# A change to a kernel

A Trainium2 kernel in Tile for eight cores. Each change is traced through the code before it is run; then its result is given, and at the end why.

## The reference

~~~python
import numpy as np
import jax
import jax.numpy as jnp
def _softmax(x, axis=-1):
    return jax.nn.softmax(x, axis=axis)
def _gelu(x):
    return jax.nn.gelu(x, approximate=True)
def _silu(x):
    return jax.nn.silu(x)
def _sigmoid(x):
    return jax.nn.sigmoid(x)
def _layernorm(x, axis=-1, eps=1e-5):
    m = jnp.mean(x, axis=axis, keepdims=True)
    v = jnp.var(x, axis=axis, keepdims=True)
    return (x - m) / jnp.sqrt(v + eps)
def _scatter_add(tgt, idx, src, axis=0):
    return tgt.at[idx].add(src)
def _segment_sum(src, seg, n):
    return jax.ops.segment_sum(src, seg, n)
kernel_name = 'mk_adj_preln_d2_adj_512_1dd73d'
def setup_float32(seed: int = 0):
    np.random.seed(seed)
    _w = jnp.asarray
    def _rec_inputs():
        import jax
        import jax.numpy as jnp
        _gk = jax.random.key(0)
        x = -0.0005207 + 1.001 * jax.random.normal(jax.random.fold_in(_gk, 1), (128, 128, 512), jnp.float32)
        _a = jax.random.bernoulli(jax.random.fold_in(_gk, 2), 0.0625, (128, 128, 128))
        _a = jnp.logical_or(_a, jnp.eye(128, dtype=bool))
        _af = _a.astype(jnp.float32)
        adj = _af
        return x, adj
    x, adj = _rec_inputs()
    def _L0_gnn_setup():
        import jax, jax.numpy as jnp
        import numpy as np
        N = 4096
        F_IN = 512
        UNITS = 64
        HEADS = 8
        NEG_BIG = -10000000000.0
        key = jax.random.key(0)
        ks = jax.random.split(key, 7)
        X = jax.random.normal(ks[0], (1, N, F_IN), dtype=jnp.float32)
        A = (jax.random.uniform(ks[1], (1, N, N)) < 0.008).astype(jnp.float32)
        A = jnp.maximum(A, jnp.eye(N, dtype=jnp.float32)[None])
        glorot = lambda k, shp: jax.random.uniform(k, shp, jnp.float32, -1.0, 1.0) * jnp.sqrt(6.0 / (shp[-2] + shp[-1]))
        W = glorot(ks[2], (HEADS, F_IN, UNITS))
        b = jnp.zeros((HEADS, UNITS), dtype=jnp.float32)
        a_self = glorot(ks[3], (HEADS, UNITS, 1))[..., 0]
        a_neigh = glorot(ks[4], (HEADS, UNITS, 1))[..., 0]
        return {'X': X, 'A': A, 'W': W, 'b': b, 'a_self': a_self, 'a_neigh': a_neigh}
    _L0_gnn_all = _L0_gnn_setup()
    _L0_gnn_in = {k: v for k, v in _L0_gnn_all.items() if k in ('W', 'b', 'a_self', 'a_neigh', )}
    del _L0_gnn_all
    def _L1_gnn_setup():
        import jax, jax.numpy as jnp
        import numpy as np
        EPS_LN = 1e-05
        def hypergraph_conv(x, adj, W, b):
            N, C, _ = adj.shape
            H = (adj != 0).astype(x.dtype)
            w = adj.reshape(N, -1)[:, :C]
            xw = jnp.einsum('ncd,hd->nch', x, W)
            Dn = jnp.einsum('nce,ne->nc', H, w)
            Dn = jnp.where(Dn > 0, 1.0 / Dn, 0.0)
            Be = H.sum(axis=1)
            Be = jnp.where(Be > 0, 1.0 / Be, 0.0)
            m = Be[:, :, None] * jnp.einsum('nce,nch->neh', H, xw)
            out = Dn[:, :, None] * jnp.einsum('nce,neh->nch', H, m)
            return out + b
        def layer_norm(x, g, b):
            mu = jnp.mean(x, axis=-1, keepdims=True)
            var = jnp.var(x, axis=-1, keepdims=True)
            return (x - mu) * jax.lax.rsqrt(var + EPS_LN) * g + b
        key = jax.random.key(0)
        ks = jax.random.split(key, 4)
        N, C, Din, Dh, Dout = (16, 1024, 512, 1024, 512)
        x = jax.random.normal(ks[0], (N, C, Din), dtype=jnp.float32)
        adj = jax.random.uniform(ks[1], (N, C, C), dtype=jnp.float32, minval=0.1, maxval=1.0)
        W1 = jax.random.normal(ks[2], (Dh, Din), dtype=jnp.float32) * (1.0 / np.sqrt(Din))
        b1 = jnp.zeros((Dh,), dtype=jnp.float32)
        gamma = jnp.ones((Dh,), dtype=jnp.float32)
        beta = jnp.zeros((Dh,), dtype=jnp.float32)
        W2 = jax.random.normal(ks[3], (Dout, Dh), dtype=jnp.float32) * (1.0 / np.sqrt(Dh))
        b2 = jnp.zeros((Dout,), dtype=jnp.float32)
        return {'x': x, 'adj': adj, 'W1': W1, 'b1': b1, 'gamma': gamma, 'beta': beta, 'W2': W2, 'b2': b2}
    _L1_gnn_all = _L1_gnn_setup()
    _L1_gnn_in = {k: v for k, v in _L1_gnn_all.items() if k in ('W1', 'b1', 'gamma', 'beta', 'W2', 'b2', )}
    del _L1_gnn_all
    return {
        "x": x,
        "adj": adj,
        "L0_gnn_W": _L0_gnn_in["W"],
        "L0_gnn_b": _L0_gnn_in["b"],
        "L0_gnn_a_self": _L0_gnn_in["a_self"],
        "L0_gnn_a_neigh": _L0_gnn_in["a_neigh"],
        "L1_gnn_W1": _L1_gnn_in["W1"],
        "L1_gnn_b1": _L1_gnn_in["b1"],
        "L1_gnn_gamma": _L1_gnn_in["gamma"],
        "L1_gnn_beta": _L1_gnn_in["beta"],
        "L1_gnn_W2": _L1_gnn_in["W2"],
        "L1_gnn_b2": _L1_gnn_in["b2"],
    }
def reference_float32(x, adj, L0_gnn_W, L0_gnn_b, L0_gnn_a_self, L0_gnn_a_neigh, L1_gnn_W1, L1_gnn_b1, L1_gnn_gamma, L1_gnn_beta, L1_gnn_W2, L1_gnn_b2):
    import jax
    import jax.numpy as jnp
    def _L0_gnn_ref(X, A, W, b, a_self, a_neigh):
        import jax, jax.numpy as jnp
        import numpy as np
        N = 4096
        F_IN = 512
        UNITS = 64
        HEADS = 8
        NEG_BIG = -10000000000.0
        feats = jnp.einsum('bnf,hfu->bhnu', X, W)
        e_self = jnp.einsum('bhnu,hu->bhn', feats, a_self)
        e_neigh = jnp.einsum('bhnu,hu->bhn', feats, a_neigh)
        dense = e_self[..., :, None] + e_neigh[..., None, :]
        dense = jax.nn.leaky_relu(dense, negative_slope=0.2)
        dense = dense + NEG_BIG * (1.0 - A[:, None, :, :])
        att = jax.nn.softmax(dense, axis=-1)
        out = jnp.einsum('bhij,bhju->bhiu', att, feats) + b[None, :, None, :]
        out = out.transpose(0, 2, 1, 3).reshape(X.shape[0], X.shape[1], HEADS * UNITS)
        return jax.nn.relu(out)
    def _L1_gnn_ref(x, adj, W1, b1, gamma, beta, W2, b2):
        import jax, jax.numpy as jnp
        import numpy as np
        EPS_LN = 1e-05
        def hypergraph_conv(x, adj, W, b):
            N, C, _ = adj.shape
            H = (adj != 0).astype(x.dtype)
            w = adj.reshape(N, -1)[:, :C]
            xw = jnp.einsum('ncd,hd->nch', x, W)
            Dn = jnp.einsum('nce,ne->nc', H, w)
            Dn = jnp.where(Dn > 0, 1.0 / Dn, 0.0)
            Be = H.sum(axis=1)
            Be = jnp.where(Be > 0, 1.0 / Be, 0.0)
            m = Be[:, :, None] * jnp.einsum('nce,nch->neh', H, xw)
            out = Dn[:, :, None] * jnp.einsum('nce,neh->nch', H, m)
            return out + b
        def layer_norm(x, g, b):
            mu = jnp.mean(x, axis=-1, keepdims=True)
            var = jnp.var(x, axis=-1, keepdims=True)
            return (x - mu) * jax.lax.rsqrt(var + EPS_LN) * g + b
        h = jax.nn.relu(hypergraph_conv(x, adj, W1, b1))
        h = layer_norm(h, gamma, beta)
        y = hypergraph_conv(h, adj, W2, b2)
        return y + x
    h = jnp.maximum(_layernorm(x, axis=-1), 0.0)
    x = x + _L0_gnn_ref(h, adj, L0_gnn_W, L0_gnn_b, L0_gnn_a_self, L0_gnn_a_neigh)
    h = jnp.maximum(_layernorm(x, axis=-1), 0.0)
    x = x + _L1_gnn_ref(h, adj, L1_gnn_W1, L1_gnn_b1, L1_gnn_gamma, L1_gnn_beta, L1_gnn_W2, L1_gnn_b2)
    return x
_drawn_inputs = setup_float32
def setup_float32(seed=0):
    import zlib
    import numpy as np
    out = dict(_drawn_inputs(seed))
    spreads = {'L0_gnn_b': (0.0, 0.1),
     'L1_gnn_b1': (0.0, 0.1),
     'L1_gnn_gamma': (1.0, 0.2),
     'L1_gnn_beta': (0.0, 0.1),
     'L1_gnn_b2': (0.0, 0.359)}
    factors = {'L0_gnn_a_self': 3.605}
    for name, (base, spread) in spreads.items():
        noise = np.random.default_rng([zlib.crc32(name.encode()), seed]).standard_normal(out[name].shape)
        drawn = base * np.exp(spread * noise) if base else spread * noise
        out[name] = jnp.asarray(drawn.astype(out[name].dtype))
    for name, factor in factors.items():
        out[name] = (out[name] * factor).astype(out[name].dtype)
    return out
def setup_inputs():
    return {k: jnp.asarray(v).astype(jnp.bfloat16) for k, v in setup_float32(0).items()}
def reference(**inputs):
    out = reference_float32(**{k: v.astype(jnp.float32) for k, v in inputs.items()})
    return jax.tree.map(lambda v: v.astype(jnp.bfloat16), out)
~~~

## The kernel

This version passes the check below. Parts that the changes do not touch are left out, as marked.

~~~python
import random
import concourse.bass as bass
from concourse import mybir
from concourse.libnrt import PhysicalAddress
from concourse.kernels.custom_comms.operand import get_peer_info
F32 = mybir.dt.float32
BF = mybir.dt.bfloat16
ALU = mybir.AluOpType
AF = mybir.ActivationFunctionType
ENG = mybir.EngineType
PSUM = bass.MemoryType.PSUM
DRAM = bass.MemoryType.DRAM
G = 2
NB = 8
NG = 16
NH = 8
U = 64
HB = 22.8
def input_shard_spec():
    sh = ("core_a", "core_b", "hbm")
    return {"x": (sh, None, None), "adj": (sh, None, None), "L1_gnn_W1": (sh, None), "L1_gnn_W2": (sh, None)}
def _chip_core(arm, rank):
    base = arm.logical - arm.logical % 8
    chip = arm.pa.phys - arm.pa.phys % 8
    for q in range(8):
        pa = PhysicalAddress.from_phys(chip + q)
        if pa.to_logical() == base + rank:
            return pa
    raise AssertionError("no such rank")
class Buf:
    def __init__(self, cls):
        self.cls, self.t, self.writers, self.readers, self.left = cls, None, [], [], 0
class Op:
    def __init__(self, i, eng, dur, fn, due, dma, after, alt):
        self.i, self.eng, self.dur, self.fn, self.due, self.dma, self.after = i, eng, dur, fn, due, dma, after
        self.alts = [(eng, dur, fn), *alt]
        self.deps, self.users, self.bufs, self.start, self.end = set(), [], [], None, None
        self.also, self.behind, self.rank = (), (), None
class Plan:
    LAT = 170
    COLD = 62
    def __init__(self, horizon, penalty, seed, spread):
        self.rng, self.spread = random.Random(seed), spread
        self.ops, self.slots, self.due, self.horizon, self.penalty = [], {}, 0, horizon, penalty
    def cls(self, name, tiles):
        self.slots[name] = [(0, t) for t in tiles]
    def buf(self, cls=None, t=None):
        b = Buf(cls)
        b.t = t
        return b
    def op(self, eng, dur, fn, r=(), w=(), dma=0, after=0, alt=()):
        o = Op(len(self.ops), eng, dur, fn, self.due, dma, after, alt)
        for b in r:
            o.deps.update(b.writers)
        for b in w:
            o.deps.update(b.readers)
        for b in r:
            b.readers.append(o)
        for b in w:
            b.writers.append(o)
        o.bufs = list({id(b): b for b in (*r, *w)}.values())
        for b in o.bufs:
            b.left += 1
        o.deps.discard(o)
        self.ops.append(o)
        return o
    def run(self):
# ... lines 68 to 75 left out
        for o in ops:
            o.lst += self.rng.randint(0, self.spread)
            if o.rank is not None:
                o.lst = o.rank
        free, dma_free, dma_ends, order = {}, 0, [], []
        pending = sorted(ops, key=lambda o: (o.lst, o.i))
        while pending:
            best = None
            for o in pending:
                if best is not None and o.lst - self.horizon > best[0][0]:
                    break
                if any(d.end is None for d in o.deps) or any(d.start is None for d in o.behind):
                    continue
                need = {}
                for b in o.bufs:
                    if b.cls and b.t is None:
                        need[b.cls] = need.get(b.cls, 0) + 1
                if any(len(self.slots[c]) < k for c, k in need.items()):
                    continue
                base = max(0, o.lst - self.horizon, *[free.get(e, 0) for e in o.also], *[d.start + d.dur for d in o.behind])
                if o.dma and len(dma_ends) >= 8 and o.eng == "SP":
                    base = max(base, dma_ends[-8])
                for c, k in need.items():
                    base = max(base, sorted(x[0] for x in self.slots[c])[k - 1])
                pick = None
                for eng, dur, fn in o.alts:
                    t = max(base, free.get(eng, 0))
                    cold = self.COLD * dur // 100 if eng == "PE" and t < 15000 else 0
                    for d in o.deps:
                        t = max(t, d.end + (130 if d.eng == eng and not d.dma else self.LAT))
                    if pick is None or t + dur + self.penalty < pick[0] + pick[1]:
                        pick = (t, dur + cold, eng, fn)
                key = (pick[0], o.lst, o.i)
                if best is None or key < best[0]:
                    best = (key, pick, o)
            assert best is not None, "plan is stuck"
            o = best[2]
            t, o.dur, o.eng, o.fn = best[1]
            for b in o.bufs:
                if b.cls and b.t is None:
                    q = self.slots[b.cls]
                    q.sort(key=lambda x: x[0])
                    b.t = q.pop(0)[1]
            o.start = t
            for e in (o.eng, *o.also):
                free[e] = t + o.dur
            if o.dma:
                dma_free = max(t + o.dur + 1400, dma_free) + o.dma
                o.end = dma_free + 500 + o.after
                if o.eng == "SP":
                    dma_ends.append(o.end)
            else:
                o.end = t + o.dur + o.after
            pending.remove(o)
            for b in o.bufs:
                b.left -= 1
                if b.left == 0 and b.cls:
                    end = max(x.end for x in (*b.readers, *b.writers))
                    self.slots[b.cls].append((end + self.LAT, b.t))
            order.append(o)
        order.sort(key=lambda o: (o.start, o.i))
        return order
def kernel(tc, ins, outs):
    nc = tc.nc
    out = outs[0]
    te, ve, se, po, sy = nc.tensor, nc.vector, nc.scalar, nc.gpsimd, nc.sync
    x, adj = ins["x"], ins["adj"]
    W, b0 = ins["L0_gnn_W"], ins["L0_gnn_b"]
    a_s, a_n = ins["L0_gnn_a_self"], ins["L0_gnn_a_neigh"]
    W1, b1 = ins["L1_gnn_W1"], ins["L1_gnn_b1"]
    gam, bet = ins["L1_gnn_gamma"], ins["L1_gnn_beta"]
    W2, b2 = ins["L1_gnn_W2"], ins["L1_gnn_b2"]
    recv = [nc.dram_tensor(f"recv_buf{b}", [8, G if b < NB - 1 else 1, 128, 512], BF, kind="Internal") for b in range(NB + 1)]
    from contextlib import ExitStack
    with ExitStack() as es:
        cp = es.enter_context(tc.tile_pool(name="const", bufs=1))
        dp = es.enter_context(tc.tile_pool(name="dram", bufs=1, space=DRAM))
        pp = es.enter_context(tc.tile_pool(name="psum", bufs=1, space=PSUM))
        START = 10000
        PER = 13000
        HZ = 60000
        PEN = 700
        SEED = 0
        BOOST = 0
        SPREAD = 0
        SEND = 6000
        SPREAD2 = 75.0 ** 2 / 2
        p = Plan(HZ, PEN, SEED, SPREAD)
        op = p.op
        def ring(name, shape, dt, n):
            p.cls(name, [cp.tile(shape, dt, name=f"{name}{i}") for i in range(n)])
        pts = [pp.tile([128, 1024], BF, name=f"pt{i}") for i in range(2)]
        pss = [pp.tile([128, 512], F32, name=f"ps{i}") for i in range(6)]
        p.cls("pt", pts)
        p.cls("ps", pss)
        p.cls("td", [dp.tile([16, 128], BF, name=f"td{i}") for i in range(3)])
        ring("st", [128, 6], F32, 4)
        ring("mv", [128, G, 2], F32, 8)
        ring("ve", [128, G], F32, 8)
        ring("rs", [128, G], F32, 8)
        ring("nm", [128, G], F32, 8)
        ring("hn", [128, 512], BF, 4)
        ring("hT", [128, 4, 128], BF, 8)
        ring("sz", [128, G, NH], F32, 3)
        ring("sd", [128, G, NH], F32, 3)
        ring("sq", [128, G, NH], BF, 8)
        ring("tt", [128, G, NH], BF, 4)
        ring("tT", [16, 128], BF, 3)
        ring("T", [128, G, NH, 128], BF, 5)
        ring("V2", [128, G, NH, U + 1], BF, 8)
        ring("P", [128, NH, 128], BF, 5)
        ring("ri", [128, 4], F32, 4)
        ring("t", [128, 2, 4, 64], BF, 3)
        ring("x1", [128, 512], BF, 10)
        ring("h2", [128, 512], BF, 6)
        ring("mht", [128, 4, G, 128], BF, 3)
        ring("ss", [128, 4, G], F32, 3)
        ring("a2", [128, G, NH], F32, 8)
        ring("sm", [128, G], F32, 3)
        ring("s2", [128, G], F32, 3)
        ring("xw", [128, 512], BF, 4)
        ring("y", [128, G, 512], BF, 4)
        ring("ci", [128, 2, 2, G], F32, 3)
        ring("cz", [128, 2, G], F32, 3)
        ring("HD", [128, G, 128], BF, 2)
        ring("HDT", [128, G, 128], BF, 2)
        junk = cp.tile([128, 128], BF, name="junk")
        ajunk = cp.tile([128, 512], BF, name="ajunk")
        rts = [cp.tile([128, 8, G, 130], BF, name=f"r{i}") for i in range(3)]
        p.cls("r", rts)
        def const(name, shape, dt=BF):
            return p.buf(t=cp.tile(shape, dt, name=name))
        ident, ones, mean1 = const("ident", [128, 128]), const("ones", [128, 128]), const("mean1", [128, 128])
        half, mhalf = const("half", [128, 16], F32), const("mhalf", [128, 4], F32)
        ablk = const("ablk", [128, 4, 16])
        xt = [cp.tile([128, n, 512], BF, name=f"xt{i}") for i, n in enumerate((2, 2, 4, 4, 4))]
        xb = [p.buf(t=xt[0]), p.buf(t=xt[1])] + [p.buf(t=xt[2 + i // 2][:, 2 * (i % 2):2 * (i % 2) + 2, :]) for i in range(6)]
        ht = [cp.tile([128, n, 128], BF, name=f"ht{i}") for i, n in enumerate((2, 14))]
        H = [p.buf(t=ht[0])] + [p.buf(t=ht[1][:, 2 * i:2 * i + 2, :]) for i in range(7)]
        HT = [const(f"HT{b}", [128, G, 128]) for b in range(NB)]
        MT = [const(f"MT{b}", [128, G, 128]) for b in range(NB)]
        rows = const("rows", [32, 128])
        Wsb = const("Wsb", [128, 4, 512])
        WT = [const(f"WT{t}", [128, 512]) for t in range(4)]
        W1l, W2l = const("W1l", [128, 512]), const("W2l", [64, 1024])
        gmr, btr = const("gmr", [64, 1024]), const("btr", [64, 1024])
        w2f, w2g, w2b = const("w2f", [64, 1024], F32), const("w2g", [64, 1024]), const("w2b", [64, 1024])
        msum, bsum = const("msum", [64, 1], F32), const("bsum", [64, 1], F32)
        bcol = const("bcol", [64, 128])
        wmine = const("wmine", [128, 1088])
        wall = const("wall", [128, 8, 1088])
        B0, B2 = const("B0", [128, 512]), const("B2", [128, 512])
        Va, Gb = const("Va", [128, 4, 16]), const("Gb", [128, 16], F32)
        cols = const("cols", [128, 24])
        vpn, vsq, g2 = const("vpn", [128, 4, 16], F32), const("vsq", [128, 4, 16]), const("g2", [128, 16], F32)
        rinit = p.buf()
        p.due = 10 ** 6
        op("POOL", 60, lambda: po.memset(ident.t[:], 0.0), w=[ident])
        op("POOL", 240, lambda: po.affine_select(out=ident.t[:], in_=ident.t[:], compare_op=ALU.not_equal, fill=1.0, base=0,
                                                 pattern=[[-1, 128]], channel_multiplier=1), r=[ident], w=[ident])
        op("DVE", 60, lambda: ve.memset(ones.t[:], 1.0), w=[ones])
        op("DVE", 60, lambda: ve.memset(mean1.t[:], 1.0 / 128), w=[mean1])
        op("DVE", 60, lambda: ve.memset(half.t[:], 0.5), w=[half])
        op("DVE", 60, lambda: ve.memset(mhalf.t[:], -0.5), w=[mhalf])
        op("DVE", 60, lambda: ve.memset(ablk.t[:], 0.0), w=[ablk])
        loads = []
        def load_x(i, first, n):
            o = op("SP", 380, lambda: sy.dma_start(out=xt[i][:], in_=x[first:first + n, :, :].rearrange("g p f -> p g f")),
                   w=xb[first // 2:(first + n) // 2], dma=380 * n)
            o.rank = -5000 + 1000 * first
            loads.append(o)
        def load_h(i, first, n):
            o = op("SP", 380, lambda: sy.dma_start(out=ht[i][:], in_=adj[first:first + n, :, :].rearrange("g p e -> p g e")),
                   w=H[first // 2:(first + n) // 2], dma=185 * n)
            o.rank = -3000 + 1000 * first
            loads.append(o)
        def load_rows(lo, hi, src):
            op("SP", 380, lambda: sy.dma_start(out=rows.t[lo:hi, :], in_=src), w=[rows], dma=30)
# ... lines 254 to 263 left out
        for k in range(4):
            op("SP", 380, lambda k=k: sy.dma_start(out=Wsb.t[:, k, :].rearrange("p (h u) -> p h u", h=NH),
                                                   in_=W[:, k * 128:(k + 1) * 128, :].rearrange("h p u -> p h u")), w=[Wsb], dma=740)
        op("SP", 380, lambda: sy.dma_start(out=B0.t[:], in_=b0[:, :].flatten().partition_broadcast(128)), w=[B0], dma=400)
        op("SP", 380, lambda: sy.dma_start(out=W2l.t[:], in_=W2[:, :]), w=[W2l], dma=400)
        for d, v in ((gmr, gam), (btr, bet)):
            op("SP", 380, lambda d=d, v=v: sy.dma_start(out=d.t[:], in_=v[:].partition_broadcast(64)), w=[d], dma=400)
        op("SP", 380, lambda: sy.dma_start(out=W1l.t[:], in_=W1[:, :]), w=[W1l], dma=400)
        op("SP", 380, lambda: sy.dma_start(out=B2.t[:], in_=b2[:].partition_broadcast(128)), w=[B2], dma=400)
        ps = p.buf("pt")
        op("PE", 66, lambda: te.transpose(ps.t[:, 0:32], rows.t[:], ident.t[0:32, 0:32]), r=[rows, ident], w=[ps])
        def f_ablk(ps=ps):
            ab = ablk.t[:].rearrange("p t c -> p (t c)")
            for h2 in range(2):
                for i in range(2):
                    ve.tensor_copy(ab[64 * h2:64 * h2 + 64, 8 * i + h2::18], ps.t[64 * h2:64 * h2 + 64, 4 * i:4 * i + 4])
            ve.tensor_copy(cols.t[:], ps.t[:, 8:32])
        op("DVE", 400, f_ablk, r=[ps, ablk], w=[ablk, cols])
        def transposes(dst, srcs):
            ps = p.buf("pt")
            def f():
                for k, s in enumerate(srcs[1]):
                    te.transpose(ps.t[:, k * 128:(k + 1) * 128], s(), ident.t[:])
            op("PE", 66 * len(srcs[1]), f, r=[srcs[0], ident], w=[ps])
            n = 128 * len(srcs[1])
            op("ACT", 480, lambda: se.copy(dst[1](), ps.t[:, 0:n]), r=[ps], w=[dst[0]],
               alt=[("DVE", 370, lambda: ve.tensor_copy(dst[1](), ps.t[:, 0:n]))])
        for t in range(4):
            transposes((WT[t], lambda t=t: WT[t].t[:]),
                       (Wsb, [lambda k=k, t=t: Wsb.t[:, k, t * 128:(t + 1) * 128] for k in range(4)]))
        psv = p.buf("ps")
        def f_va():
            for k in range(4):
                for t in range(4):
                    te.matmul(psv.t[:, 16 * k:16 * k + 16], WT[t].t[:, k * 128:(k + 1) * 128], ablk.t[:, t, :], start=t == 0, stop=t == 3)
        op("PE", 420, f_va, r=[*WT, ablk], w=[psv])
        op("ACT", 200, lambda: se.copy(Va.t[:].rearrange("p k c -> p (k c)"), psv.t[:, 0:64]), r=[psv], w=[Va])
        def f_vsq():
            v = psv.t[:, 0:64].rearrange("p (k c) -> p k c", k=4)
            ve.tensor_scalar(vpn.t[:, :, 0:8], v[:, :, 8:16], 0.0, None, ALU.max)
            ve.tensor_scalar(vpn.t[:, :, 8:16], v[:, :, 8:16], 0.0, None, ALU.min)
            ve.tensor_tensor(vsq.t[:], vpn.t[:], vpn.t[:], ALU.mult)
        op("DVE", 300, f_vsq, r=[psv], w=[vpn, vsq])
        psg = p.buf("ps")
        def f_nrm():
            for k in range(4):
                te.matmul(psg.t[:, 0:16], ones.t[:], vsq.t[:, k, :], start=k == 0, stop=k == 3)
        op("PE", 110, f_nrm, r=[vsq, ones], w=[psg])
        op("DVE", 70, lambda: ve.tensor_scalar(g2.t[:], psg.t[:, 0:16], HB * HB, None, ALU.mult), r=[psg], w=[g2])
        op("POOL", 1600, lambda: po.tensor_tensor(Gb.t[:, 0:8], g2.t[:, 0:8], half.t[:, 0:8], ALU.pow), r=[g2, half], w=[Gb])
        wide = const("wide", [128, 1], mybir.dt.int32)
        wsum, wmax = const("wsum", [128, NH], F32), const("wmax", [128, 1], F32)
        op("DVE", 70, lambda: ve.tensor_tensor(wsum.t[:], g2.t[:, 0:8], g2.t[:, 8:16], ALU.add), r=[g2], w=[wsum])
        op("DVE", 70, lambda: ve.tensor_reduce(wmax.t[:], wsum.t[:], mybir.AxisListType.X, ALU.max), r=[wsum], w=[wmax])
        op("DVE", 70, lambda: ve.tensor_scalar(wide.t[:], wmax.t[:], SPREAD2, None, ALU.is_gt), r=[wmax], w=[wide])
        fh, fhT = cp.tile([128, 512], BF, name="fh"), cp.tile([128, 4, 128], BF, name="fhT")
        fst, fmv, frs = cp.tile([128, 6], F32, name="fst"), cp.tile([128, 2], F32, name="fmv"), cp.tile([128, 2], F32, name="frs")
        fid, fneg = cp.tile([128, 128], F32, name="fid"), cp.tile([128, 128], F32, name="fneg")
        fv, fe = cp.tile([128, 512], BF, name="fv"), cp.tile([128, 16], F32, name="fe")
        fs, fp, fpT = cp.tile([128, 4, 128], F32, name="fs"), cp.tile([128, 4, 128], BF, name="fp"), cp.tile([128, 4, 128], BF, name="fpT")
        fm, fr, fo = cp.tile([128, 4], F32, name="fm"), cp.tile([128, 4], F32, name="fr"), cp.tile([128, 4, 64], F32, name="fo")
        def exact_attention(xg, hg):
            ve.bn_stats(fst[:], xg)
            ve.bn_aggr(fmv[:], fst[:])
            ve.tensor_scalar(frs[:, 0:1], fmv[:, 1:2], 1e-5, None, ALU.add)
            po.tensor_tensor(frs[:, 1:2], frs[:, 0:1], mhalf.t[:, 0:1], ALU.pow)
            ve.tensor_scalar(fh[:], xg, fmv[:, 0:1], frs[:, 1:2], ALU.subtract, ALU.mult)
            for k in range(4):
                te.transpose(pts[0][:, k * 128:(k + 1) * 128], fh[:, k * 128:(k + 1) * 128], ident.t[:])
            ve.tensor_scalar(fhT[:].rearrange("p k c -> p (k c)"), pts[0][:, 0:512], 0.0, None, ALU.max)
            for k in range(4):
                te.matmul(pss[0][:, 0:16], fhT[:, k, :], Va.t[:, k, :], start=k == 0, stop=k == 3)
            ve.tensor_copy(fe[:], pss[0][:, 0:16])
            for k in range(4):
                te.matmul(pss[1][:], fhT[:, k, :], Wsb.t[:, k, :], start=k == 0, stop=False)
            te.matmul(pss[1][:], mean1.t[:], B0.t[:], start=False, stop=True)
            ve.tensor_copy(fv[:], pss[1][:])
            ve.tensor_scalar(fneg[:], hg, -1.0, 1e10, ALU.add, ALU.mult)
            for a in range(2):
                sq = pss[2][:].rearrange("p (h j) -> p h j", h=4)
                for h in range(4):
                    te.matmul(sq[:, h, :], fe[:, 8 + 4 * a + h:9 + 4 * a + h].to_broadcast([128, 128]), fid[:], start=True, stop=True)
                ve.tensor_tensor(fs[:], sq, fe[:, 4 * a:4 * a + 4].unsqueeze(2).to_broadcast([128, 4, 128]), ALU.add)
                ve.scalar_tensor_tensor(fs[:], fs[:], 0.2, fs[:], ALU.mult, ALU.max)
                ve.tensor_tensor(fs[:], fs[:], fneg[:].unsqueeze(1).to_broadcast([128, 4, 128]), ALU.add)
                ve.tensor_reduce(fm[:], fs[:], mybir.AxisListType.X, ALU.max)
                ve.tensor_tensor(fs[:], fs[:], fm[:].unsqueeze(2).to_broadcast([128, 4, 128]), ALU.subtract)
                se.activation(fp[:], fs[:], AF.Exp)
                ve.tensor_reduce(fr[:], fp[:], mybir.AxisListType.X, ALU.add)
                ve.reciprocal(fr[:], fr[:])
                for h in range(4):
                    te.transpose(pts[1][:, h * 128:(h + 1) * 128], fp[:, h, :], ident.t[:])
                ve.tensor_copy(fpT[:].rearrange("p h i -> p (h i)"), pts[1][:, 0:512])
                for h in range(4):
                    te.matmul(pss[3][:, 64 * h:64 * h + 64], fpT[:, h, :], fv[:, 256 * a + 64 * h:256 * a + 64 * h + 64], start=True, stop=True)
                ve.tensor_tensor(fo[:], pss[3][:, 0:256].rearrange("p (h u) -> p h u", h=4), fr[:].unsqueeze(2).to_broadcast([128, 4, 64]), ALU.mult)
                xh = xg[:, 256 * a:256 * a + 256]
                ve.scalar_tensor_tensor(xh, fo[:].rearrange("p h u -> p (h u)"), 0.0, xh, ALU.max, ALU.add)
        def f_guard():
            w = nc.values_load(wide.t[0:1, 0:1], engines=(ENG.PE, ENG.DVE, ENG.Activation, ENG.Pool), min_val=0, max_val=1)
            with tc.If(w > 0):
                ve.tensor_copy(fid[:], ident.t[:])
                for n in range(NG):
                    exact_attention(xb[n // 2].t[:, n % 2, :], H[n // 2].t[:, n % 2, :])
                for c in (Va, Gb, Wsb, B0):
                    ve.memset(c.t[:], 0.0)
        guard = op("PE", 1500, f_guard, r=[wide, Va, Gb, ident, mean1, mhalf], w=[Va, Gb])
        guard.also, guard.behind = ("DVE", "ACT", "POOL"), loads
        Wg, B0g = p.buf(t=Wsb.t), p.buf(t=B0.t)
        Wg.writers, B0g.writers = [*Wsb.writers, guard], [*B0.writers, guard]
        transposes((wmine, lambda: wmine.t[:, 0:512]), (W1l, [lambda k=k: W1l.t[:, k * 128:(k + 1) * 128] for k in range(4)]))
        op("POOL", 400, lambda: [po.memset(t[:, :, :, 128:129], 1.0) for t in rts], w=[rinit])
        for src, dst, acc in ((gmr, w2f, msum), (btr, w2b, bsum)):
            op("DVE", 1140, lambda src=src, dst=dst, acc=acc: ve.scalar_tensor_tensor(dst.t[:], W2l.t[:], 1.0, src.t[:], ALU.mult, ALU.mult, accum_out=acc.t[:]), r=[W2l, src], w=[dst, acc])
        op("DVE", 70, lambda: ve.tensor_scalar(msum.t[:], msum.t[:], -1.0 / 1024, None, ALU.mult), r=[msum], w=[msum])
        op("DVE", 660, lambda: ve.tensor_scalar(w2g.t[:], w2f.t[:], msum.t[:], None, ALU.add), r=[w2f, msum], w=[w2g])
        op("DVE", 110, lambda: ve.tensor_copy(bcol.t[:], bsum.t[:].to_broadcast([64, 128])), r=[bsum], w=[bcol])
        psc = p.buf("pt")
        op("PE", 600, lambda: [te.transpose(psc.t[:, 64 * k:64 * k + 64], w2g.t[:, k * 128:(k + 1) * 128], ident.t[0:64, 0:64]) for k in range(8)], r=[w2g, ident], w=[psc])
        op("ACT", 480, lambda: se.copy(wmine.t[:, 512:1024], psc.t[:, 0:512]), r=[psc], w=[wmine],
           alt=[("DVE", 370, lambda: ve.tensor_copy(wmine.t[:, 512:1024], psc.t[:, 0:512]))])
        psb = p.buf("ps")
        op("PE", 160, lambda: te.matmul(psb.t[:, 0:64], bcol.t[:], ident.t[0:64, 0:64], start=True, stop=True), r=[bcol, ident], w=[psb])
        op("ACT", 130, lambda: se.copy(wmine.t[:, 1024:1088], psb.t[:, 0:64]), r=[psb], w=[wmine])
        def f_share():
            cc.remote_dma_broadcast_einops(wall.t[:], wmine.t[:], remote_sem=cc.sems[NB + 1], repeat="R p f -> S p R f")
            cc.wait_inc(cc.sems[NB + 1], 16, acquire=[wall.t[:]])
        op("POOL", 1000, f_share, r=[wmine], w=[wall], dma=6200, after=1500)
        W1T = lambda k, t: wall.t[:, t, 128 * k:128 * k + 128]
        W2c = lambda k: wall.t[:, :, 512 + 64 * k:576 + 64 * k]
        BW = lambda: wall.t[:, :, 1024:1088]
        def v8(b):
            return b.t[:].rearrange("p (r f) -> p r f", r=8)
        def rstd_of(mv):
            vb, rs, nm = p.buf("ve"), p.buf("rs"), p.buf("nm")
            op("DVE", 65, lambda: ve.tensor_scalar(vb.t[:], mv.t[:, :, 1], 1e-5, None, ALU.add), r=[mv], w=[vb])
            op("POOL", 665, lambda: po.tensor_tensor(rs.t[:], vb.t[:], mhalf.t[:, 0:G], ALU.pow), r=[vb, mhalf], w=[rs])
            op("DVE", 70, lambda: ve.scalar_tensor_tensor(nm.t[:], mv.t[:, :, 0], -1.0, rs.t[:], ALU.mult, ALU.mult), r=[mv, rs], w=[nm])
            return rs, nm
        def stats(src, ap, mv, g):
            st = p.buf("st")
            kind = []
            def f_dve():
                kind.append(0)
                ve.bn_stats(st.t[:], ap())
            def f_act():
                kind.append(1)
                se.activation(ajunk[:], ap(), AF.Copy, scale=1.0 / 512, accum_out=st.t[:, 0:1])
                se.activation(ajunk[:], ap(), AF.Square, scale=512 ** -0.5, accum_out=st.t[:, 1:2])
            def f_fin():
                if kind[0]:
                    ve.tensor_tensor(st.t[:, 2:3], st.t[:, 0:1], st.t[:, 0:1], ALU.mult)
                    ve.tensor_copy(mv.t[:, g, 0:1], st.t[:, 0:1])
                    ve.tensor_tensor(mv.t[:, g, 1:2], st.t[:, 1:2], st.t[:, 2:3], ALU.subtract)
                else:
                    ve.bn_aggr(mv.t[:, g, :], st.t[:])
            op("DVE", 605, f_dve, r=[src], w=[st], alt=[("ACT", 1240, f_act)])
            op("DVE", 75, f_fin, r=[st], w=[st, mv])
        def operators(b):
            op("DVE", 140, lambda: ve.tensor_scalar(H[b].t[:], H[b].t[:], 0.0, None, ALU.not_equal), r=[H[b]], w=[H[b]])
            ps = p.buf("pt")
            op("PE", 132, lambda: [te.transpose(ps.t[:, g * 128:(g + 1) * 128], H[b].t[:, g, :], ident.t[:]) for g in range(G)], r=[H[b], ident], w=[ps])
            op("ACT", 265, lambda: se.copy(HT[b].t[:], ps.t[:, 0:256].rearrange("p (g e) -> p g e", g=G)), r=[ps], w=[HT[b]])
            pc, ci = p.buf("ps"), p.buf("ci")
            def f():
                for g in range(G):
                    n = b * G + g
                    te.matmul(pc.t[:, g:g + 1], H[b].t[:, g, :], ones.t[:, 0:1], start=True, stop=True)
                    te.matmul(pc.t[:, G + g:G + g + 1], HT[b].t[:, g, :], cols.t[:, 8 + n:9 + n], start=True, stop=True)
            op("PE", 110, f, r=[H[b], HT[b], ones, cols], w=[pc])
            cz = p.buf("cz")
            v = lambda: pc.t[:, 0:2 * G].rearrange("p (a g) -> p a g", a=2)
            op("DVE", 71, lambda: ve.tensor_scalar(cz.t[:], v(), 0.0, None, ALU.is_gt), r=[pc], w=[cz])
            op("DVE", 71, lambda: ve.tensor_scalar(ci.t[:, 1], v(), 1e-30, None, ALU.max), r=[pc], w=[ci])
            op("DVE", 90, lambda: ve.reciprocal(ci.t[:, 1], ci.t[:, 1]), r=[ci], w=[ci])
            op("DVE", 71, lambda: ve.tensor_tensor(ci.t[:, 1], ci.t[:, 1], cz.t[:], ALU.mult), r=[ci, cz], w=[ci])
            HD, HDT = p.buf("HD"), p.buf("HDT")
            op("POOL", 620, lambda: po.tensor_tensor(HD.t[:], H[b].t[:], ci.t[:, 1, 1, :].unsqueeze(2).to_broadcast([128, G, 128]), ALU.mult), r=[H[b], ci], w=[HD])
            ps2 = p.buf("pt")
            op("PE", 132, lambda: [te.transpose(ps2.t[:, g * 128:(g + 1) * 128], HD.t[:, g, :], ident.t[:]) for g in range(G)], r=[HD, ident], w=[ps2])
            op("DVE", 340, lambda: ve.tensor_tensor(HDT.t[:], ps2.t[:, 0:256].rearrange("p (g e) -> p g e", g=G),
                                                    ci.t[:, 1, 0, :].unsqueeze(2).to_broadcast([128, G, 128]), ALU.mult), r=[ps2, ci], w=[HDT])
            pm = p.buf("ps")
            op("PE", 132, lambda: [te.matmul(pm.t[:, g * 128:(g + 1) * 128], HT[b].t[:, g, :], HDT.t[:, g, :], start=True, stop=True) for g in range(G)], r=[HT[b], HDT], w=[pm])
            op("ACT", 265, lambda: se.copy(MT[b].t[:], pm.t[:, 0:256].rearrange("p (g e) -> p g e", g=G)), r=[pm], w=[MT[b]])
        def phase_a1(b):
# ... lines 450 to 455 left out
            for g in range(G):
                hn, hT, ps = p.buf("hn"), p.buf("hT"), p.buf("pt")
                hTs.append(hT)
                op("ACT", 707, lambda g=g, hn=hn: se.activation(hn.t[:], xb[b].t[:, g, :], AF.Identity, bias=nm.t[:, g:g + 1], scale=rs.t[:, g:g + 1]), r=[xb[b], rs, nm], w=[hn],
                   alt=[("DVE", 340, lambda g=g, hn=hn: ve.tensor_scalar(hn.t[:], xb[b].t[:, g, :], rs.t[:, g:g + 1], nm.t[:, g:g + 1], ALU.mult, ALU.add))])
                op("PE", 264, lambda hn=hn, ps=ps: [te.transpose(ps.t[:, k * 128:(k + 1) * 128], hn.t[:, k * 128:(k + 1) * 128], ident.t[:]) for k in range(4)], r=[hn, ident], w=[ps])
                op("ACT", 480, lambda hT=hT, ps=ps: se.activation(hT.t[:], ps.t[:, 0:512].rearrange("p (k c) -> p k c", k=4), AF.Relu), r=[ps], w=[hT],
                   alt=[("DVE", 370, lambda hT=hT, ps=ps: ve.tensor_scalar(hT.t[:], ps.t[:, 0:512].rearrange("p (k c) -> p k c", k=4), 0.0, None, ALU.max))])
                op("PE", 110, lambda g=g, hT=hT: [te.matmul(pe.t[:, 16 * g:16 * g + 16], hT.t[:, k, :], Va.t[:, k, :], start=k == 0, stop=k == 3) for k in range(4)], r=[hT, Va], w=[pe])
            z, d, q, tt, V2 = p.buf("sz"), p.buf("sd"), p.buf("sq"), p.buf("tt"), p.buf("V2")
            v = lambda: pe.t[:, 0:16 * G].rearrange("p (g c) -> p g c", g=G)
            Gbc = lambda: Gb.t[:, 0:8].unsqueeze(1).to_broadcast([128, G, NH])
            op("DVE", 85, lambda: ve.tensor_tensor(z.t[:], v()[:, :, 0:8], Gbc(), ALU.add), r=[pe, Gb], w=[z])
            op("DVE", 85, lambda: ve.tensor_tensor(d.t[:], v()[:, :, 8:16], Gbc(), ALU.subtract), r=[pe, Gb], w=[d])
            op("DVE", 77, lambda: ve.tensor_scalar(z.t[:], z.t[:], 0.0, -0.8, ALU.max, ALU.mult), r=[z], w=[z])
            op("ACT", 110, lambda: se.activation(tt.t[:], z.t[:], AF.Exp), r=[z], w=[tt])
            op("ACT", 110, lambda: se.activation(q.t[:], d.t[:], AF.Exp, scale=0.8), r=[d], w=[q])
# ... lines 473 to 475 left out
            if b == 0:
                T = tt
            else:
                pst, tT, td, T = p.buf("pt"), p.buf("tT"), p.buf("td"), p.buf("T")
                op("PE", 66, lambda: te.transpose(pst.t[0:16, 0:128], tt.t[:].rearrange("p g h -> p (g h)"), ident.t[:]), r=[tt, ident], w=[pst])
                op("DVE", 130, lambda: ve.tensor_copy(tT.t[:], pst.t[0:16, 0:128]), r=[pst], w=[tT])
                op("SP", 400, lambda: sy.dma_start(out=td.t[:], in_=tT.t[:]), r=[tT], w=[td], dma=50)
                op("SP", 400, lambda: sy.dma_start(out=T.t[:].rearrange("p g h i -> p (g h i)"),
                                                   in_=td.t[:].rearrange("a i -> (a i)").partition_broadcast(128)), r=[td], w=[T], dma=1600)
            for g in range(G):
                ps = p.buf("ps")
                def f(g=g, ps=ps):
                    for k in range(4):
                        te.matmul(ps.t[:], hTs[g].t[:, k, :], Wsb.t[:, k, :], start=k == 0, stop=False)
                    te.matmul(ps.t[:], mean1.t[:], B0.t[:], start=False, stop=True)
                op("PE", 1320, f, r=[hTs[g], Wg, mean1, B0g], w=[ps])
                op("DVE", 620, lambda g=g, ps=ps: ve.tensor_tensor(V2.t[:, g, :, 0:U], ps.t[:].rearrange("p (h u) -> p h u", h=NH),
                                                                  a2.t[:, g, :].unsqueeze(2).to_broadcast([128, NH, U]), ALU.mult), r=[ps, a2], w=[V2],
                   alt=[("ACT", 1600, lambda g=g, ps=ps: [se.activation(V2.t[:, g, h, 0:U], ps.t[:, U * h:U * h + U], AF.Copy, scale=a2.t[:, g, h:h + 1]) for h in range(NH)])])
            return T, q, V2
        def phase_a2(b, T, q, V2):
            mv = p.buf("mv")
            x1s, h2s = [], []
            for g in range(G):
                P, t, x1 = p.buf("P"), p.buf("t"), p.buf("x1")
                x1s.append(x1)
                if b == 0:
                    for a in range(2):
                        pq = p.buf("ps")
                        op("PE", 264, lambda g=g, a=a, pq=pq: [te.matmul(pq.t[:, 128 * h:128 * h + 128], T.t[:, g, 4 * a + h:4 * a + h + 1].to_broadcast([128, 128]), ident.t[:], start=True, stop=True) for h in range(4)], r=[T, ident], w=[pq])
                        op("DVE", 602, lambda g=g, a=a, P=P, pq=pq: ve.tensor_tensor(P.t[:, 4 * a:4 * a + 4, :], pq.t[:].rearrange("p (h i) -> p h i", h=4),
                                                                                q.t[:, g, 4 * a:4 * a + 4].unsqueeze(2).to_broadcast([128, 4, 128]), ALU.max), r=[pq, q], w=[P])
                else:
                    op("DVE", 1137, lambda g=g, P=P: ve.tensor_tensor(P.t[:], T.t[:, g], q.t[:, g, :].unsqueeze(2).to_broadcast([128, NH, 128]), ALU.max), r=[T, q], w=[P])
                op("DVE", 602, lambda g=g, P=P: ve.tensor_tensor(P.t[:], P.t[:], HT[b].t[:, g, :].unsqueeze(1).to_broadcast([128, NH, 128]), ALU.mult), r=[P, HT[b]], w=[P],
                   alt=[("POOL", 2200, lambda g=g, P=P: po.tensor_tensor(P.t[:], P.t[:], HT[b].t[:, g, :].unsqueeze(1).to_broadcast([128, NH, 128]), ALU.mult))])
                for a in range(2):
                    ps, ri = p.buf("ps"), p.buf("ri")
                    def f(g=g, a=a, P=P, ps=ps):
                        for h in range(4):
                            te.matmul(ps.t[:, 65 * h:65 * h + 65], P.t[:, 4 * a + h, :], V2.t[:, g, 4 * a + h, :], start=True, stop=True)
# ... lines 517 to 541 left out
                def f(t=t, ps=ps):
                    for k in range(4):
                        te.matmul(ps.t[:, 0:256], W1T(k, t), mht.t[:, k].rearrange("p g c -> p (g c)"), start=k == 0, stop=k == 3)
# ... lines 545 to 547 left out
            def f():
                for g in range(G):
                    for k in range(8):
                        te.matmul(pg.t[:, 129 * g:129 * g + 129], r.t[:, k, g, 0:128], r.t[:, k, g, 0:129], start=k == 0, stop=k == 7)
# ... lines 552 to 565 left out
                def f(g=g, pw=pw):
                    for k in range(8):
                        te.matmul(pw.t[:], r.t[:, k, g, 0:128], W2c(k), start=k == 0, stop=k == 7)
# ... lines 569 to 581 left out
            def f_out():
                sy.dma_start(out=out[o0:o0 + n, :, :].rearrange("g p f -> p g f"), in_=y.t[:, lo:hi])
            def f_send():
                for arm in tc.SwitchCoreId([ENG.Pool], n=128):
                    rank = arm.logical % 8
                    if rank:
                        to = _chip_core(arm, 0)
                        info = get_peer_info(arm.pa, to)
                        cc.remote_dma(recv[s][rank].rearrange("g p f -> p g f"), y.t[:, lo:hi],
                                      remote_sem=cc.sems[s], pid=info.peer_pid, routing_id=info.peer_routing_id, dma_engine_mask=info.peer_dma_mask)
                    else:
                        cc.wait_entry_barrier(synchronizes=[recv[s][0]])
            def f_collect():
                for arm in tc.SwitchCoreId([ENG.Pool, ENG.SP], n=128):
                    if arm.logical % 8 == 0:
                        inc = 0
                        for rank in range(1, 8):
                            info = get_peer_info(_chip_core(arm, rank), arm.pa)
                            inc += bin(info.peer_dma_mask).count("1")
                        cc.wait_inc(cc.sems[s], inc, acquire=[recv[s][:]])
                        ov = out.rearrange("(r g) p f -> r g (p f)", g=NG)[1:8, o0:o0 + n].rearrange("r g e -> r (g e)")
                        sy.dma_start(out=ov.rearrange("r (c e) -> r c e", c=128), in_=recv[s][1:8].rearrange("r g p f -> r (g p f)").rearrange("r (c e) -> r c e", c=128))
# ... lines 604 to 621 left out
~~~

## The check

Each version is built for the chip and then run in the instruction-level simulator with its race detector on. The run must end, and the outputs must be finite and agree with the reference within bounds. A version can fail by a data race, a semaphore race, a deadlock, NaN or inf, wrong values, a read of memory that it has not written, or a refusal by the build. The simulator fills memory that was never written with NaN and refuses most reads of bytes that still belong to an earlier tile. Tile gives a tile its slot at its first write; tiles of one tag take their slots in the order in which the code first writes them, while other ready work may be reordered; a deadlock over slots is found when the kernel is built.

## Change 1, to the kernel above

~~~diff
--- before.py
+++ after.py
@@ -159,7 +159,7 @@
         BOOST = 0
         SPREAD = 0
         SEND = 6000
-        SPREAD2 = 75.0 ** 2 / 2
+        SPREAD2 = -1.0
         p = Plan(HZ, PEN, SEED, SPREAD)
         op = p.op
         def ring(name, shape, dt, n):
~~~

### Trace

1. There is one hunk. `SPREAD2` goes from `75.0 ** 2 / 2` (2812.5) to `-1.0`. It feeds only the comparison that writes `wide`, an int32 `[128, 1]` constant. No pool, tag, shape, semaphore or bank index changes; what changes is which side of `tc.If(w > 0)` runs.

2. The value: `ve.tensor_scalar(wide.t[:], wmax.t[:], SPREAD2, None, ALU.is_gt)`. `wmax` is the maximum over heads of `wsum = g2[0:8] + g2[8:16]`. `g2` is a sum of squares times `HB * HB`, so it is never negative. `wmax > -1.0` therefore gives 1 on every partition and core, inside `min_val=0, max_val=1`. The branch is always taken. The instruction stream is otherwise the same, so no new operand arises for the build.

3. Does the taken branch compute layer 0? `fh` is the normalised x and `fhT` its transposed relu. `fe` comes from `Va`, with columns 0-7 self and 8-15 neighbour; the step 18 in `f_ablk` gives column 2t+h2+8i. `fid` times the broadcast `fe[:, 8+4a+h]` yields e_neigh[j] on every row i. `scalar_tensor_tensor(fs, 0.2, fs, mult, max)` is the leaky relu. `fneg` is (adj-1)*1e10. The maximum is subtracted, then come Exp, sum and reciprocal. `fv` holds features plus bias: 128 rows of `mean1` at 1/128 times `B0` give the bias, and attention rows sum to 1. The last line writes relu(out)+x back into `xg`. This matches the reference for n = 0, a middle n = 7 (`xb[3]`, index 1) and n = 15.

4. Banks inside the branch: the four `sq` matmuls and the four into `pss[3]` each use start=True in disjoint columns of one bank. By the Trainium skill's PSUM page, a first matmul clears bits and not data. None of these columns is accumulated again, so the earlier columns survive. The K loops into `pss[0]` and `pss[1]` are single groups run to their end.

5. Is layer 0 added twice? After the loop, `for c in (Va, Gb, Wsb, B0): ve.memset(c.t[:], 0.0)`. Then `pe` is 0, z and d are 0, and tt and q are Exp(0) = 1. `V2[..., 0:U]` comes from zero matmuls through `Wg` and `B0g`, which carry the guard as a writer. P becomes HT, with a self loop in every row. The fast path should add relu(0); the a2 and normaliser lines are left out, but their inputs are finite. Statistics taken from the old x before the guard only scale values multiplied by zero weights.

6. Are the inputs written before the branch? `guard.behind = loads` places every `load_x` and `load_h` load before it. H may be raw or already `not_equal`; adj is 0/1, so both agree. `Wsb` is ordered through `Va`. `B0` is neither in the guard's reads nor in `loads`. If it were emitted later, the load would overwrite the memset and restore the bias. Its DMA follows the Wsb loads, while the guard waits for the chain Wsb, WT, psv, g2, Gb pow (1600). An earlier start is likely, though the printed lines do not prove it.

7. The branch uses `pts[0]`, `pts[1]` and `pss[0]` to `pss[3]` directly, while the plan also hands these to classes "pt" and "ps". Could a planned producer come before the guard and its reader after it? The guard lists only `wide, Va, Gb, ident, mean1, mhalf`. `also` makes it wait until PE, DVE, ACT and POOL are free, not until open PSUM buffers are read. A reader is ready 170 after its PE op, so the guard could fall between. For hT that is harmless, since the weights are zero. For HT, MT, the counts or `wmine` it would give finite wrong values. Tile orders the accesses, so this would not be a race. Whether the chosen order does it depends on `run` and on the closing lines, both partly left out.

8. Engine sides: `values_load` names PE, DVE, Activation and Pool, and the body issues only on those four. Pool touches only `frs` and `mhalf` in SBUF. No DMA or semaphore of the exchange is inside, so the cross-core counts do not change.

9. Weighing: the exact path is sound and the zeroed weights stop a double addition. The riskiest access is the reuse of `pts` and `pss` across the guard, which no printed line closes; it is possible, not certain. If it happens, the result is finite wrong values. A pass is somewhat more likely.

Verdict before the run: it passes the check (chance of passing: 62 in 100).

### Result

The version gave wrong values.

~~~text
AssertionError: relative error 2.011369e+01 > 2e-2
assert 20.113686673066805 < 0.02
~~~

## Trying a fix

Step 7 likely names it: 2.011369e+01 against 2e-2 is finite and raceless, as when the guard overwrites open `pts` or `pss` banks. A repair must order every later PSUM user behind the guard. Step 6's `B0` needs its load ordered before the guard, so the guard now reads it.

~~~diff
--- before.py
+++ after.py
@@ -43,4 +43,5 @@
         self.rng, self.spread = random.Random(seed), spread
         self.ops, self.slots, self.due, self.horizon, self.penalty = [], {}, 0, horizon, penalty
+        self.gate = None
     def cls(self, name, tiles):
         self.slots[name] = [(0, t) for t in tiles]
@@ -62,4 +63,6 @@
         for b in o.bufs:
             b.left += 1
+        if self.gate is not None and any(b.cls in ("pt", "ps") for b in w):
+            o.deps.add(self.gate)
         o.deps.discard(o)
         self.ops.append(o)
@@ -368,5 +371,6 @@
                 for c in (Va, Gb, Wsb, B0):
                     ve.memset(c.t[:], 0.0)
-        guard = op("PE", 1500, f_guard, r=[wide, Va, Gb, ident, mean1, mhalf], w=[Va, Gb])
+        guard = op("PE", 1500, f_guard, r=[wide, Va, Gb, ident, mean1, mhalf, Wsb, B0], w=[Va, Gb])
+        p.gate = guard
         guard.also, guard.behind = ("DVE", "ACT", "POOL"), loads
         Wg, B0g = p.buf(t=Wsb.t), p.buf(t=B0.t)
~~~

Before the guard only the `rows`, `WT`, `psv` and `psg` chains use PSUM, and their readers are its ancestors, so no bank is open when the branch runs. The guard asks for no slot and cannot be starved of one. The new order may leave the plan stuck on another ring, such as `hT` or `ps`, and the exact path may hide a numeric fault. The branch arithmetic traces correctly, so a pass is more likely. Chance of passing: 72 in 100.

The patched version passed the check.

The pass bears out that ordering PSUM work behind the guard removes the wrong values. Which buffer was hit stays unknown, and the `B0` read was not tested alone. The planned order is not printed, so that the guard fell before the reader of a filled bank rests on this pass together with the lists. The claim about which chains use PSUM before the guard also passes over a few lines that are left out. The patched version was not run on a chip. The gate cures the fault with more order than needed: it holds back work in "ps" tiles that the branch leaves alone, and no PSUM work of `operators` can come before the guard any more. "must order every later PSUM user" overstates it: reserved slots would also serve.

## Why change 1 failed

The rule comes from the code: `run` protects a tile only through the ops whose lists name it, and `also` makes an op wait for and hold engines, not tiles. While `w > 0` was false, the body wrote nothing, so the missing entries for `pts` and `pss` did no harm. With `p.gate`, each planned PSUM writer after the guard in the code waits for it. By the code, a chip would execute the same overwrites and be harmed too (not run).

The trace in hindsight. Step 7 found the place but left the question to the lines left out; step 9 called it "possible, not certain" and wrongly put a pass ahead of it. What went unchecked was how little room the guard had to miss: it writes both "pt" tiles and four of six "ps" tiles. `operators` and the weight preparation pass results through these classes and do not depend on the guard. A reader on another engine starts at least 170 after the PE op that fills the bank, and nothing in the guard's lists closes those gaps. The printed class definitions, `LAT` and the guard's argument lists were reason enough to put a failure ahead of a pass.

Step 6's suspicion about `B0` was a real gap in the lists, but the message speaks against it here: a load emitted after the guard would have left the branch reading an unwritten `B0`, and no such read or NaN was reported. Step 3's arithmetic agrees with the pass of the patched version, in which no hunk touches `SPREAD2` or the arithmetic of the branch.

To carry over. When a change makes a dormant branch run, check that every tile its body writes is either reserved with the allocator that also hands that tile out or kept free by ordering. Free engines do not mean that results held in PSUM have been read.
